# A change to a kernel

A Trainium2 kernel in raw Bass. Each change is traced through the code before it is run; then its result is given, and at the end why.

## The inputs

From the reference program:

~~~python
kernel_name = 'mk_adj_preln_d1_adj_r2_99bdff'
_drawn_inputs = setup_inputs
def setup_inputs(seed: int=0):
    np.random.seed(seed)
    _w = jnp.asarray
    def _rec_inputs():
        import jax
        import jax.numpy as jnp
        _gk = jax.random.key(seed)
        x = 7.22e-05 + 1 * jax.random.normal(jax.random.fold_in(_gk, 1), (16, 512, 512), jnp.float32)
        _a = jax.random.bernoulli(jax.random.fold_in(_gk, 2), 0.00390625, (16, 512, 512))
        _a = jnp.logical_or(_a, jnp.swapaxes(_a, -1, -2))
        _a = jnp.logical_or(_a, jnp.eye(512, dtype=bool))
        adj = _a.astype(jnp.int32)
        return (x, adj)
    x, adj = _rec_inputs()
    def _L0_gnn_setup():
        import jax, jax.numpy as jnp
        import numpy as np
        import math
        D_MODEL = 512
        N_HEADS = 16
        D_HEAD = D_MODEL // N_HEADS
        B, S = (4, 1024)
        key = jax.random.key(seed)
        ks = jax.random.split(key, 10)
        x = jax.random.normal(ks[0], (B, S, D_MODEL), dtype=jnp.float32)
        mask = jax.random.randint(ks[1], (B, S, S), 0, 2, dtype=jnp.int32)
        eye = jnp.eye(S, dtype=jnp.int32)[None]
        mask = jnp.maximum(mask, eye)
        std = 1.0 / math.sqrt(D_MODEL)
        Wq = jax.random.normal(ks[2], (D_MODEL, D_MODEL), dtype=jnp.float32) * std
        Wk = jax.random.normal(ks[3], (D_MODEL, D_MODEL), dtype=jnp.float32) * std
        Wv = jax.random.normal(ks[4], (D_MODEL, D_MODEL), dtype=jnp.float32) * std
        Wo = jax.random.normal(ks[5], (D_MODEL, D_MODEL), dtype=jnp.float32) * std
        bq = jnp.zeros((D_MODEL,), dtype=jnp.float32)
        bk = jnp.zeros((D_MODEL,), dtype=jnp.float32)
        bv = jnp.zeros((D_MODEL,), dtype=jnp.float32)
        bo = jnp.zeros((D_MODEL,), dtype=jnp.float32)
        return {'x': x, 'mask': mask, 'Wq': Wq, 'bq': bq, 'Wk': Wk, 'bk': bk, 'Wv': Wv, 'bv': bv, 'Wo': Wo, 'bo': bo}
    _L0_gnn_all = _L0_gnn_setup()
    _L0_gnn_in = {k: v for k, v in _L0_gnn_all.items() if k in ('Wq', 'bq', 'Wk', 'bk', 'Wv', 'bv', 'Wo', 'bo')}
    del _L0_gnn_all
    return {'x': x, 'adj': adj, 'L0_gnn_Wq': _L0_gnn_in['Wq'], 'L0_gnn_bq': _L0_gnn_in['bq'], 'L0_gnn_Wk': _L0_gnn_in['Wk'], 'L0_gnn_bk': _L0_gnn_in['bk'], 'L0_gnn_Wv': _L0_gnn_in['Wv'], 'L0_gnn_bv': _L0_gnn_in['bv'], 'L0_gnn_Wo': _L0_gnn_in['Wo'], 'L0_gnn_bo': _L0_gnn_in['bo']}
def setup_inputs(seed=0):
    import zlib
    import numpy as np
    out = dict(_drawn_inputs(seed))
    spreads = {'L0_gnn_bq': (0.0, 0.645),
     'L0_gnn_bk': (0.0, 0.8),
     'L0_gnn_bv': (0.0, 0.1),
     'L0_gnn_bo': (0.0, 0.1)}
    factors = {}
    for name, (base, spread) in spreads.items():
        noise = np.random.default_rng([zlib.crc32(name.encode()), seed]).standard_normal(out[name].shape)
        drawn = base * np.exp(spread * noise) if base else spread * noise
        out[name] = jnp.asarray(drawn.astype(out[name].dtype))
    for name, factor in factors.items():
        out[name] = (out[name] * factor).astype(out[name].dtype)
    return out
~~~

## The kernel

This version passes the check below. Parts that the changes do not touch are left out, as marked.

~~~python
from contextlib import ExitStack
import concourse.bass as bass
from concourse import mybir
ALU = mybir.AluOpType
ACT = mybir.ActivationFunctionType
F32 = mybir.dt.float32
F32R = mybir.dt.float32r
BF16 = mybir.dt.bfloat16
I32 = mybir.dt.int32
P = 128
HEADS = 16
GROUP = 4
NT = 4
# ... lines 14 to 19 stand in the diff
LN_EPS = 1e-5
STACK = 96
P_RING = 8
PRODUCTS_AT = {0: range(0, 4), 1: range(4, 8), 3: range(8, 12)}
ON_GPSIMD, LAST_ON_GPSIMD = (4, 5, 6, 12, 13, 14, 15), (4, 12)
# ... lines 25 to 34 stand in the diff
RING = []
for _u in range(SLOTS):
    _c = [x for x in TURNS.get(_u, ()) if x[0] == "c"]
    RING += _c + [("s", _u)] + [x for x in TURNS.get(_u, ()) if x not in _c]
LAST_OUT_AT = {20: (0, 0), 24: (0, 1), 37: (0, 2), 38: (0, 3), 39: (1, 0), 40: (1, 1), 41: (1, 2), 42: (1, 3), 50: (2, 0),
               52: (2, 1), 54: (2, 2), 56: (2, 3)}
O_HI_AT = {16: 0, 31: 1, 47: 2, 63: 3}
O_LO_AT = {17: 0, 32: 1, 48: 2, 63: 3}
C_AT = {4: (1, -1), 20: (2, -1), 36: (3, -1), 52: (0, 0)}
def attention_block(nc, x, adj, Wq, bq, Wk, bk, Wv, bv, Wo, bo, out):
    B, S, D = x.shape
    DH = D // HEADS
    SCALE = float(DH) ** -0.5
    assert S == NT * P and D == NT * P and DH * GROUP == P
    x_rows = x.rearrange("b (t p) d -> (b t) p d", p=P)
    adj_rows = adj.rearrange("b (t p) d -> (b t) p d", p=P)
    out_rows = out.rearrange("b (t p) d -> (b t) p d", p=P)
    with ExitStack() as ctx:
        def sb(name, shape, dt):
            return ctx.enter_context(nc.sbuf_tensor(name, shape, dt))
        def sem(name):
            return ctx.enter_context(nc.semaphore(name))
        w_hi = {n: sb(f"w{n}_hi", [P, NT, D], F32R) for n in "qkvo"}
        w_lo = {n: sb(f"w{n}_lo", [P, NT, D], F32R) for n in "qkvo"}
        hT_hi = sb("hT_hi", [P, NT, S], F32R)
        hT_lo = sb("hT_lo", [P, NT, S], F32R)
        q_stack = sb("q_stack", [STACK + 2, NT, GROUP, S], F32R)
        k_stack = sb("k_stack", [STACK + 2, NT, GROUP, S], F32R)
        v_sb = sb("v_sb", [P, 6, D], F32)
        oT_hi = sb("oT_hi", [P, NT, S], F32R)
        oT_lo = sb("oT_lo", [P, NT, S], F32R)
        x_tile = sb("x_tile", [P, NT, D], F32)
        adj_tile = sb("adj_tile", [P, S], I32)
        bias_q = sb("bias_q", [P, NT, S], BF16)
        bias_k = sb("bias_k", [P, NT // 2, S], BF16)
        keep_k = sb("keep_k", [P, NT // 2, S], I32)
# ... lines 71 to 73 left out
        y_tile = sb("y_tile", [P, 2, D], F32)
        cols = sb("cols", [P, 3 * NT + 1], F32)
        bq_col, bk_col, bv_col = (cols[:, NT * i:NT * i + NT] for i in range(3))
        minus_half = cols[:, 3 * NT:3 * NT + 1]
        bo_row = sb("bo_row", [P, D], F32)
# ... lines 79 to 82 left out
        rstd = sb("rstd", [P, 2, 1], F32)
        neg_max = sb("neg_max", [P, 2, 16], F32)
        exp_sum = sb("exp_sum", [P, 16], F32)
        c_all = sb("c_all", [P, 16], F32)
        c_parts = sb("c_parts", [P, 2, 16], F32R)
        c_rows = sb("c_rows", [32, P], F32R)
        ps1 = ctx.enter_context(nc.psum_tensor("ps1", [P, 3, S], F32))
# ... lines 90 to 105 stand in the diff
        c_in = sem("c_in")
        stats_done, aggr_done = sem("stats_done"), sem("aggr_done")
        var_done, rstd_done, norm_done = sem("var_done"), sem("rstd_done"), sem("norm_done")
        h_turned, h_hi_done, h_lo_done = sem("h_turned"), sem("h_hi_done"), sem("h_lo_done")
        bias_done = sem("bias_done")
        m_turned, bias_k_done, m_done = sem("m_turned"), sem("bias_k_done"), sem("m_done")
        qkv_done, out_done = sem("qkv_done"), sem("out_done")
        qk_hi_done, qk_lo_done = sem("qk_hi_done"), sem("qk_lo_done")
        v_done = sem("v_done")
        scores1, masked_max, exp1_done = sem("scores1"), sem("masked_max"), sem("exp1_done")
        ln_done, c_sum_done, c_hi_done, c_lo_done = sem("ln_done"), sem("c_sum_done"), sem("c_hi_done"), sem("c_lo_done")
        c_turned, c_rows_done = sem("c_turned"), sem("c_rows_done")
        scores2, exp2_done = sem("scores2"), sem("exp2_done")
        vector_masked, gpsimd_masked = sem("vector_masked"), sem("gpsimd_masked")
        pv_done, o_hi_done, o_lo_done = sem("pv_done"), sem("o_hi_done"), sem("o_lo_done")
        y_plus_bo, y_done = sem("y_plus_bo"), sem("y_done")
        w_staged = {"q": probs[:, 0:4, :], "k": probs[:, 4:8, :], "v": v_sb[:, 2:6, :], "o": probs[:, 0:4, :]}
        LAST = B - 1
        last_turn_bank = (B * len(RING) + RING.index(("c", 3, -1))) % 3
        last_out = [psP[:, 0, :], psP[:, 1, :]] + [ps1[:, i, :] for i in range(3) if i != last_turn_bank]
        def x_view(b, t):
# ... lines 127 to 142 stand in the diff
            return max(count, 0)
        def pass1(k, u):
            return (k, u - S1_AT) if u >= S1_AT else (k - 1, u + SLOTS - S1_AT)
        def bank1(k, item):
            return ps1[:, (k * len(RING) + RING.index(item)) % 3, :]
        def pass2(k, u):
            return (k, u - S2_AT) if u >= S2_AT else (k - 1, u + SLOTS - S2_AT)
# ... lines 150 to 158 left out
        def load_stack(queue, b, i, pieces=("hi0", "lo", "hi1")):
            if not have(b):
                return
            kind, g = QK_ORDER[i]
            stack = q_stack if kind == "q" else k_stack
            lo_row = 64 if kind == "q" else 32
            hi_rows = [r for r in (0, 32, 64) if r != lo_row]
            queue.wait_ge(scores2, due(64 * (b - 1) + 16 * (g + 1)))
            for piece in pieces:
                if piece == "lo":
                    queue.wait_ge(qk_lo_done, due(8 * b + i + 1))
                    row, part = lo_row, part_lo
                else:
                    queue.wait_ge(qk_hi_done, due(8 * b + i + 1))
                    row, part = hi_rows[int(piece[2])], part_hi
                for j in range(GROUP):
                    queue.dma_start(stack[row:row + 32, g, j, :].bitcast(F32),
                                    part[32 * j:32 * j + 32, i % 2, :].bitcast(F32)).then_inc(stack_in[kind], 16)
        def halves(b, g):
            return [slice(0, S // 2), slice(S // 2, S)] if (b, g) == (LAST, NT - 1) else [slice(0, S)]
# ... lines 179 to 183 left out
        def _(sp):
            def load_x(b, t):
                if have(b):
                    row = 4 * b + t
                    sp.wait_ge(h_turned, due(4 * (b - 1) + t + 1))
                    sp.dma_start(x_view(b, t), x_rows[bass.ds(row, 1)].rearrange("a p d -> (a p) d")
                                 ).then_inc(x_landed(b, t)[0], 16)
# ... lines 191 to 199 stand in the diff
                    if b == LAST and t >= 2:
                        sp.wait_ge(h_turned, 4 * B)
                    else:
                        sp.wait_ge(y_out[t % 2], due(16 * (2 * b + t // 2)))
                    sp.dma_start(y_view(b, t), x_rows[bass.ds(row, 1)].rearrange("a p d -> (a p) d")
                                 ).then_inc(last_y_in[t - 2] if b == LAST and t >= 2 else y_in[t % 2], 16)
            def store_y(b, t):
                if have(b):
                    row = 4 * b + t
                    sp.wait_ge(y_done, due(4 * b + t + 1))
                    sp.dma_start(out_rows[bass.ds(row, 1)].rearrange("a p d -> (a p) d"), y_view(b, t)
# ... lines 211 to 222 stand in the diff
                    if u in (48, 50) and k - 1 == LAST: load_y(LAST, (u - 44) // 2)
                    if u % 4 == 1:
# ... lines 225 to 249 stand in the diff
        @block.gpsimd
        def _(pool):
            nc.gpsimd.memset(ident[:], 0.0).then_inc(ident_done, 1)
            nc.gpsimd.memset(minus_half, -0.5).then_inc(ident_done, 1)
            pool.wait_ge(ident_done, 2)
            nc.gpsimd.affine_select(out=ident[:], in_=ident[:], compare_op=ALU.not_equal, fill=1.0, base=0,
                                    pattern=[[-1, P]], channel_multiplier=1).then_inc(ident_done, 1)
            def form_rstd(b, t):
                if have(b):
                    pool.wait_ge(aggr_done, due(4 * b + t + 1))
                    nc.gpsimd.tensor_scalar(mean_var[:, t % 2, 1:2], mean_var[:, t % 2, 1:2], LN_EPS, None, ALU.add
                                            ).then_inc(var_done, 1)
                    pool.wait_ge(var_done, due(4 * b + t + 1))
                    nc.gpsimd.tensor_tensor(rstd[:, t % 2, :], mean_var[:, t % 2, 1:2], minus_half, ALU.pow
                                            ).then_inc(rstd_done, 1)
            def add_bo(b, t):
                if have(b):
                    if b == LAST:
                        pool.wait_ge(c_lo_done, 4 * B)
                    if b == LAST and t >= 2:
                        pool.wait_ge(last_y_in[t - 2], 16)
                    else:
# ... lines 272 to 277 stand in the diff
                    pool.wait_ge(m_done, due(2 * b + kt // 2 + 1))
                pool.wait_ge(exp2_done, due(64 * b + n + 1))
                bits = probs[:, n % P_RING, :].bitcast(I32)
# ... lines 281 to 287 stand in the diff
                    if u == 8 and k - 2 != LAST: add_bo(k - 2, 2)
                    if u == 12 and k - 2 != LAST: add_bo(k - 2, 3)
# ... lines 290 to 308 stand in the diff
            def wait_stack_loaded(k, i):
                kind, n = QK_ORDER[i]
                if have(k):
                    act.wait_ge(stack_in[kind], due(192 * (4 * k + n + 1)))
            def load_c(b, g):
                if have(b):
                    act.wait_ge(c_rows_done, due(4 * b + g + 1))
                    for part in range(2):
# ... lines 317 to 345 stand in the diff
                        col = 4 * j + qt
                        act.wait_ge(masked_max, due(64 * b + n + 1))
                        if n % 16 == 0:
                            act.wait_ge(ln_done, due(4 * b + g))
                        item = bank1(k if u else k - 1, ("s", (u - 1) % SLOTS))
                        nc.scalar.activation(item, item, ACT.Exp, scale=-1.0,
                                             bias=neg_max[:, g % 2, col:col + 1],
                                             accum_out=exp_sum[:, col:col + 1]).then_inc(exp1_done, 1)
                        if n % 16 == 15:
                            act.wait_ge(exp1_done, due(64 * b + n + 1))
                            act.wait_ge(c_lo_done, due(4 * b + g))
                            nc.scalar.activation(c_all[:], exp_sum[:], ACT.Ln).then_inc(ln_done, 1)
                    if u in O_HI_AT and have(k - 1):
                        g = O_HI_AT[u]
# ... lines 360 to 365 stand in the diff
                    if u % 4 == 0:
                        T = (u // 4 - 1) % 16
                        kind, n, b = tile_at(k if u else k - 1, T) or (None, None, None)
                        if kind in ("q", "k"):
                            i = QK_ORDER.index((kind, n))
                            act.wait_ge(qkv_done, due(qkv_before(b, kind, n) + 1))
                            wait_stack_loaded(*((b, i - 2) if i >= 2 else (b - 1, i + 6)))
# ... lines 373 to 385 stand in the diff
                            act.wait_ge(pv_done, due(16 * b + n // 4 - 1))
                        act.wait_ge(scores2, due(64 * b + n + 1))
                        nc.scalar.activation(probs[:, n % P_RING, :], ps2[:, n % 2, :], ACT.Exp, scale=SCALE
                                             ).then_inc(exp2_done, 1)
                    for kind, n, rel in TURNS.get(u - 1, ()):
                        if kind == "c":
                            load_c(k + rel, n)
                    for kind, n, rel in TURNS.get(u, ()):
                        if kind == "h" and have(k):
# ... lines 395 to 397 left out
                            nc.scalar.activation(hT_hi[:, :, P * n:P * n + P], bank1(k, (kind, n, rel)).rearrange("p (t q) -> p t q", q=P),
                                                 ACT.Relu).then_inc(h_hi_done, 1)
                        if kind == "m" and have(k + rel):
# ... lines 401 to 404 left out
                            nc.scalar.activation(bias_k[:, n, :], turned[:, 0:S], ACT.Identity).then_inc(bias_k_done, 1)
                            act.wait_ge(gpsimd_masked, due(gpsimd_before(64 * (b - 1) + 48 + 8 * n + 8)))
                            nc.scalar.activation(keep_k[:, n, :], turned[:, S:2 * S], ACT.Identity,
                                                 scale=-1.0 / MASKED, bias=1.0).then_inc(m_done, 1)
            blocks(step, first=0)
        @block.vector
        def _(dve):
            def wait_stack_loaded(k, i):
                kind, n = QK_ORDER[i]
                if have(k):
                    dve.wait_ge(stack_in[kind], due(192 * (4 * k + n + 1)))
            def ln_stats(b, t):
                if have(b):
                    dve.wait_ge(*x_landed(b, t))
                    dve.wait_ge(aggr_done, due(4 * b + t))
                    nc.vector.bn_stats(stats[:], x_view(b, t)).then_inc(stats_done, 1)
                    dve.wait_ge(norm_done, due(4 * b + t - 1))
                    dve.wait_ge(stats_done, due(4 * b + t + 1))
                    nc.vector.bn_aggr(mean_var[:, t % 2, :], stats[:]).then_inc(aggr_done, 1)
            def normalise(b, t):
                if have(b):
                    dve.wait_ge(rstd_done, due(4 * b + t + 1))
                    nc.vector.tensor_scalar(x_view(b, t), x_view(b, t), mean_var[:, t % 2, 0:1],
                                            rstd[:, t % 2, :], ALU.subtract, ALU.mult).then_inc(norm_done, 1)
            def form_bias(b, t):
# ... lines 430 to 437 stand in the diff
                nc.vector.tensor_tensor(c_all[:], neg_max[:, g % 2, :], c_all[:], ALU.subtract).then_inc(c_sum_done, 1)
                dve.wait_ge(c_sum_done, due(4 * b + g + 1))
                dve.wait_ge(c_turned, due(4 * b + g))
                nc.vector.tensor_scalar(c_parts[:, 0, :], c_all[:], 1.0 / SCALE, None, ALU.mult).then_inc(c_hi_done, 1)
                dve.wait_ge(c_hi_done, due(4 * b + g + 1))
                nc.vector.scalar_tensor_tensor(out=c_parts[:, 1, :], in0=c_all[:], scalar=1.0 / SCALE,
                                               in1=c_parts[:, 0, :].bitcast(F32), op0=ALU.mult, op1=ALU.subtract
                                               ).then_inc(c_lo_done, 1)
            def take_turn(k, kind, n, rel):
# ... lines 447 to 449 left out
                if kind == "h":
                    dve.wait_ge(h_hi_done, due(4 * b + n + 1))
                    nc.vector.scalar_tensor_tensor(
                        out=hT_lo[:, :, P * n:P * n + P], in0=bank1(k, (kind, n, rel)).rearrange("p (t q) -> p t q", q=P), scalar=0.0,
                        in1=hT_hi[:, :, P * n:P * n + P].bitcast(F32), op0=ALU.max, op1=ALU.subtract
                    ).then_inc(h_lo_done, 1)
                elif kind == "c":
# ... lines 457 to 485 stand in the diff
                            take_turn(k, kind, n, rel)
                    b, n = pass1(k, u)
                    if have(b):
                        g, qt, j = n // 16, n % 16 // 4, n % 4
                        col = 4 * j + qt
                        if g == 0 and j == 0:
                            dve.wait_ge(bias_done, due(4 * b + qt + 1))
                        dve.wait_ge(scores1, due(64 * b + n + 1))
                        nc.vector.tensor_tensor_reduce(bank1(k, ("s", u)), bank1(k, ("s", u)), bias_q[:, qt, :], -SCALE, 3.0e38,
# ... lines 495 to 497 left out
                    if have(b) and not on_gpsimd(b, n):
                        kt = n % 16 // 4
                        if n < 16 and kt % 2 == 0:
                            dve.wait_ge(bias_k_done, due(2 * b + kt // 2 + 1))
                        elif n < 16:
                            dve.wait_ge(m_done, due(2 * b + kt // 2 + 1))
                        dve.wait_ge(exp2_done, due(64 * b + n + 1))
                        tile = probs[:, n % P_RING, :]
                        if kt % 2 == 0:
                            nc.vector.scalar_tensor_tensor(out=tile, in0=bias_k[:, kt // 2, :], scalar=-MASKED, in1=tile,
                                                           op0=ALU.add, op1=ALU.min).then_inc(vector_masked, 1)
                        else:
                            nc.vector.scalar_tensor_tensor(out=tile, in0=keep_k[:, kt // 2, :], scalar=-MASKED, in1=tile,
                                                           op0=ALU.mult, op1=ALU.min).then_inc(vector_masked, 1)
# ... lines 512 to 518 left out
                    if u in O_LO_AT and have(k - 1):
                        g = O_LO_AT[u]
                        for i, half in enumerate(halves(k - 1, g)):
                            dve.wait_ge(o_hi_done, due(4 * (k - 1) + g + 1 + i))
                            nc.vector.scalar_tensor_tensor(out=oT_lo[:, g, half], in0=psO[:, half], scalar=bv_col[:, g:g + 1],
                                                           in1=oT_hi[:, g, half].bitcast(F32), op0=ALU.add, op1=ALU.subtract
                                                           ).then_inc(o_lo_done, 1)
                    if u % 4 == 1 and u != 17 or u == 18:
                        T = (u // 4 - 1) % 16
                        done = tile_at(k if u >= 4 else k - 1, T)
                        if k - 2 == LAST and T < NT:
                            done = ("o", T, LAST)
                        kind, n, b = done or (None, None, None)
                        if kind == "o":
                            dve.wait_ge(out_done, due(4 * b + n + 1))
# ... lines 534 to 540 stand in the diff
                        elif kind in ("q", "k"):
                            i = QK_ORDER.index((kind, n))
                            dve.wait_ge(qk_hi_done, due(8 * b + i + 1))
                            bias = (bq_col if kind == "q" else bk_col)[:, n:n + 1]
                            wait_stack_loaded(*((b, i - 2) if i >= 2 else (b - 1, i + 6)))
# ... lines 546 to 558 stand in the diff
            def wait_tile_out(k, T):
                while tile_at(k, T) is None:
                    k, T = (k, T - 2) if T >= 2 else (k - 1, T + 14)
                    if k < 0:
                        return
                kind, n, b = tile_at(k, T)
                if kind == "o":
                    pe.wait_ge(y_done, due(4 * b + n + 1))
                elif kind == "v":
                    pe.wait_ge(v_done, due(4 * b + n + 1))
                else:
                    i = QK_ORDER.index((kind, n))
                    pe.wait_ge(qk_hi_done, due(8 * b + i + 1))
                    pe.wait_ge(qk_lo_done, due(8 * b + i + 1))
            def wait_bank1(k, item):
                at = k * len(RING) + RING.index(item) - 3
                while at >= 0:
                    kb, i = divmod(at, len(RING))
                    at -= 3
# ... lines 578 to 587 left out
                    if kind == "h":
                        pe.wait_ge(h_hi_done, due(4 * b + n + 1))
                        pe.wait_ge(h_lo_done, due(4 * b + n + 1))
                    elif kind == "m":
# ... lines 592 to 595 left out
            def three_products(acc, w_h, w_l, m_h, m_l, kt):
                nc.tensor.matmul(acc, w_h, m_h, start=(kt == 0), stop=False)
                nc.tensor.matmul(acc, w_h, m_l, start=False, stop=False)
                return nc.tensor.matmul(acc, w_l, m_h, start=False, stop=(kt == NT - 1))
            def project(k, u):
                T = u // 4
                if tile_at(k, T) is None or u % 4 not in PRODUCTS_AT:
                    return
                for i in PRODUCTS_AT[u % 4]:
                    product(k, T, i // 3, i % 3)
            def product(k, T, kt, i):
# ... lines 607 to 619 stand in the diff
                acc = psP[:, T % 2, :]
                rows = slice(P * n, P * n + P)
                if kind in "qk":
                    w_h, w_l, m_h, m_l = w_hi[kind][:, kt, rows], w_lo[kind][:, kt, rows], hT_hi[:, kt, :], hT_lo[:, kt, :]
                elif kind == "v":
                    w_h, w_l, m_h, m_l = hT_hi[:, kt, rows], hT_lo[:, kt, rows], w_hi["v"][:, kt, :], w_lo["v"][:, kt, :]
                else:
                    w_h, w_l, m_h, m_l = oT_hi[:, kt, rows], oT_lo[:, kt, rows], w_hi["o"][:, kt, :], w_lo["o"][:, kt, :]
                last = nc.tensor.matmul(acc, w_l if i == 2 else w_h, m_l if i == 1 else m_h,
                                        start=(kt == 0 and i == 0), stop=(kt == NT - 1 and i == 2))
                if kt == NT - 1 and i == 2:
                    last.then_inc(out_done if kind == "o" else qkv_done, 1)
            def turn(k, kind, n, rel):
# ... lines 633 to 637 left out
                if kind == "h":
                    pe.wait_ge(norm_done, due(4 * b + n + 1))
                    for t in range(NT):
                        last = nc.tensor.transpose(bank[:, P * t:P * t + P], x_view(b, n)[:, P * t:P * t + P], ident[:])
                    last.then_inc(h_turned, 1)
                elif kind == "m":
                    pe.wait_ge(bias_done, due(4 * b + 4))
                    for i in range(2 * NT):
                        key_tile, t = 2 * n + i // NT, i % NT
                        last = nc.tensor.transpose(bank[:, 64 * i:64 * i + 64].bitcast(BF16),
                                                   bias_q[:, t, P * key_tile:P * key_tile + P], ident_b)
# ... lines 649 to 653 left out
            def project_last(g, n):
                half = (g == NT - 1 and n >= 2)
# ... lines 656 to 659 left out
                elif g == 0:
                    pe.wait_ge(exp1_done, 64 * B)
                rows = slice(P * n, P * n + P)
                last = three_products(last_out[n], oT_hi[:, g, rows], oT_lo[:, g, rows], w_hi["o"][:, g, :], w_lo["o"][:, g, :], g)
                if g == NT - 1:
                    last.then_inc(out_done, 1)
            def step(k, parity):
                for u in range(SLOTS):
                    if k == B and u in LAST_OUT_AT:
# ... lines 669 to 675 stand in the diff
                    for kind, n, rel in TURNS.get(u, ()):
                        if kind == "c":
                            turn(k, kind, n, rel)
                    b, n = pass1(k, u)
                    if have(b):
                        g, qt, j = n // 16, n % 16 // 4, n % 4
# ... lines 682 to 684 left out
                        wait_bank1(k, ("s", u))
                        nc.tensor.matmul(bank1(k, ("s", u)), q_stack[0:STACK, g, j, P * qt:P * qt + P],
                                         k_stack[0:STACK, g, j, :], start=True, stop=True).then_inc(scores1, 1)
                    b, n = pass2(k, u)
                    if have(b):
                        g, kt, j = n // 16, n % 16 // 4, n % 4
# ... lines 691 to 697 stand in the diff
                                         start=True, stop=True).then_inc(scores2, 1)
                    project(k, u)
                    if u % 4 == 2 and have(k - 1):
                        b, n = k - 1, u // 4
                        g, kt = n // 4, n % 4
                        if kt == 0:
                            pe.wait_ge(o_hi_done, due(4 * b + g))
                            pe.wait_ge(o_lo_done, due(4 * b + g))
                        if g == 0:
                            pe.wait_ge(v_done, due(4 * b + kt + 1))
# ... lines 708 to 710 left out
                        for j in range(GROUP):
                            at = DH * (GROUP * g + j)
                            last = nc.tensor.matmul(psO[32 * j:32 * j + 32, :], v_sb[:, (4 * b + kt) % 6, at:at + DH],
                                                    probs[:, (4 * n + j) % P_RING, :], start=(kt == 0), stop=(kt == NT - 1))
                        last.then_inc(pv_done, 1)
# ... lines 716 to 736 left out
~~~

## The check

Each version is built for the chip and then run in the instruction-level simulator with its race detector on. The run must end, and the outputs must be finite and agree with the reference within bounds. A version can fail by a data race, a semaphore race, a deadlock, NaN or inf, wrong values, a read of memory that it has not written, or a refusal by the build. The simulator fills memory that was never written with NaN and refuses most reads of bytes that still belong to an earlier tile.

## Change 1, to the kernel above

~~~diff
--- before.py
+++ after.py
@@ -14,6 +14,8 @@
 SLOTS = 64
 S1_AT, S2_AT = 35, 60
 ADJ_AT = (17, 24, 30, 36)
+FIRST_BIAS_AT = (26, 29, 31, 33)
+FIRST_STATS_AT, FIRST_NORM_AT = (20, 22, 25, 28), (22, 25, 28, 30)
 BIAS_AT = (24, 30, 36, 46)
 STATS_AT, RSTD_AT, NORM_AT = (26, 35, 46, 55), (28, 37, 47, 56), (30, 43, 50, 60)
 MASKED = -2.0 ** 100
@@ -25,10 +27,7 @@
 TILES = ([("o", t) for t in range(4)]
          + [("q", 0), ("k", 0), ("v", 0), ("q", 1), ("k", 1), ("v", 1), ("q", 2), ("k", 2),
             ("v", 2), ("v", 3), ("q", 3), ("k", 3)])
-FIRST_TILES = [None, ("v", 0), ("v", 1), ("v", 2), ("q", 0), ("k", 0), ("v", 3), ("q", 1), ("k", 1), None, ("q", 2),
-               ("k", 2), None, None, ("q", 3), ("k", 3)]
 QKV_TILES = [x for x in TILES if x[0] != "o"]
-FIRST_QKV_TILES = [x for x in FIRST_TILES if x]
 QK_ORDER = [x for x in TILES if x[0] in "qk"]
 TURNS = {1: [("h", 0, 0)], 3: [("m", 1, -1)], 5: [("h", 1, 0)], 8: [("c", 1, -1)], 10: [("h", 2, 0)], 13: [("h", 3, 0)],
          24: [("c", 2, -1)], 40: [("c", 3, -1)], 53: [("m", 0, 0)], 56: [("c", 0, 0)]}
@@ -90,16 +89,16 @@
         ps2 = ctx.enter_context(nc.psum_tensor("ps2", [P, 2, S], F32))
         psP = ctx.enter_context(nc.psum_tensor("psP", [P, 2, S], F32))
         psO = ctx.enter_context(nc.psum_tensor("psO", [P, S], F32))
-        w_in = {n: sem(f"w{n}_in") for n in "qko"}
-        wv_in = [sem(f"wv_in{t}") for t in range(NT)]
+        w_in = {n: [sem(f"w{n}_in{h}") for h in range(2)] for n in "qkvo"}
         cols_in, cols_turned, cols_done = sem("cols_in"), sem("cols_turned"), sem("cols_done")
         bo_in, ones_done = sem("bo_in"), sem("ones_done")
         w_hi_done = {n: sem(f"w{n}_hi_done") for n in "qkvo"}
-        w_lo_done = {n: sem(f"w{n}_lo_done") for n in "qkvo"}
+        w_lo_done = {n: [sem(f"w{n}_lo_done{h}") for h in range(2)] for n in "qkvo"}
+        ones_set = sem("ones_set")
         last_y_in = [sem("last_y_in2"), sem("last_y_in3")]
         ident_done = sem("ident_done")
         x_in = [sem(f"x_in{t}") for t in range(NT)]
-        adj_in = sem("adj_in")
+        adj_in, first_adj_in = sem("adj_in"), [sem(f"first_adj_in{t}") for t in range(NT)]
         y_in = [sem("y_in0"), sem("y_in1")]
         y_out = [sem("y_out0"), sem("y_out1")]
         stack_in = {"q": sem("q_stack_in"), "k": sem("k_stack_in")}
@@ -127,16 +126,20 @@
             return x_tile[:, t, :]
         def x_landed(b, t):
             return x_in[t], 16 * (b + 1)
+        def adj_view(b, t):
+            if b == 0 and t > 0:
+                return keep_k[:, t - 1, :] if t < 3 else y_tile[:, 0, :].bitcast(I32)
+            return adj_tile[:]
+        def adj_landed(b, t):
+            return (adj_in, 16 * (4 * b + t - 3)) if b else (first_adj_in[t], 16)
         def y_view(b, t):
             return x_tile[:, t, :] if b == LAST and t >= 2 else y_tile[:, t % 2, :]
         def tile_at(k, T):
-            if k == 0:
-                return FIRST_TILES[T] and FIRST_TILES[T] + (0,)
             kind, n = TILES[T]
             b = k - 2 if kind == "o" else k
             return (kind, n, b) if have(b) and (kind != "o" or b != LAST) else None
         def qkv_before(b, kind, n):
-            return 12 * b + (QKV_TILES if b else FIRST_QKV_TILES).index((kind, n))
+            return 12 * b + QKV_TILES.index((kind, n))
         def have(b):
             return 0 <= b < B
         def due(count):
@@ -191,9 +194,10 @@
             def load_adj(b, t):
                 if have(b):
                     row = 4 * b + t
-                    sp.wait_ge(bias_done, due(4 * b + t))
-                    sp.dma_start(adj_tile[:], adj_rows[bass.ds(row, 1)].rearrange("a p d -> (a p) d")
-                                 ).then_inc(adj_in, 16)
+                    if b > 0:
+                        sp.wait_ge(bias_done, 4 * b + t)
+                    sp.dma_start(adj_view(b, t), adj_rows[bass.ds(row, 1)].rearrange("a p d -> (a p) d")
+                                 ).then_inc(adj_landed(b, t)[0], 16)
             def load_y(b, t):
                 if have(b):
                     row = 4 * b + t
@@ -211,12 +215,22 @@
                                  ).then_inc(y_out[t % 2], 16)
             def load_weight(n, w):
                 if n == "o":
-                    sp.wait_ge(w_lo_done["q"], 1)
-                sp.dma_start(w_staged[n], w.rearrange("(t p) d -> p t d", p=P)).then_inc(w_in[n], 16)
+                    sp.wait_ge(w_lo_done["q"][0], 1)
+                    sp.wait_ge(w_lo_done["q"][1], 1)
+                for h in range(2):
+                    sp.dma_start(w_staged[n][:, 2 * h:2 * h + 2, :], w.rearrange("(t p) d -> p t d", p=P)[:, 2 * h:2 * h + 2, :]
+                                 ).then_inc(w_in[n][h], 16)
+            def load_ones(g):
+                sp.wait_ge(ones_set, 1)
+                sp.dma_start(k_stack[STACK:STACK + 2, g].bitcast(F32), oT_hi[0:2].bitcast(F32)).then_inc(ones_done, 16)
             def step(k, parity):
                 for u in range(SLOTS):
                     if u in (12, 14, 16, 18) and k > 0: load_x(k + 1, (u - 12) // 2)
-                    if u in ADJ_AT and (k or u != ADJ_AT[0]): load_adj(k, ADJ_AT.index(u))
+                    if u in ADJ_AT and k: load_adj(k, ADJ_AT.index(u))
+                    if k == 0 and u == 38: load_weight("o", Wo)
+                    if k == 0 and u == 44:
+                        sp.dma_start(bo_row[:], bo.rearrange("(a d) -> a d", a=1).to_broadcast([P, D])).then_inc(bo_in, 16)
+                    if k == 0 and u in (46, 48, 50, 52): load_ones((u - 46) // 2)
                     if u < 20 and u % 4 == 1 and u >= 5: store_y(k - 2, (u - 5) // 4)
                     if u in (7, 11) and k - 2 != LAST: load_y(k - 2, (u + 1) // 4)
                     if u in (44, 46): load_y(k - 1, (u - 44) // 2)
@@ -225,25 +239,18 @@
                         done = tile_at(k, u // 4 - 1) if u >= 4 else tile_at(k - 1, 15)
                         if done and done[0] in "qk" and done != ("k", 0, 0):
                             load_stack(sp, done[2], QK_ORDER.index(done[:2]))
-                        if done == ("k", 0, 0):
-                            load_stack(sp, 0, QK_ORDER.index(("k", 0)), ("lo",))
-            load_x(0, 0)
-            load_x(0, 1)
             for t in range(NT):
-                sp.dma_start(w_staged["v"][:, t, :], Wv.rearrange("(t p) d -> p t d", p=P)[:, t, :]).then_inc(wv_in[t], 16)
-            load_x(0, 2)
-            load_x(0, 3)
+                load_x(0, t)
+            load_weight("q", Wq)
+            load_weight("k", Wk)
             for i, vector in enumerate((bq, bk, bv)):
                 sp.dma_start(c_rows[NT * i:NT * i + NT, :].bitcast(F32), vector.rearrange("(t p) -> t p", p=P)).then_inc(cols_in, 16)
-            load_weight("q", Wq)
-            load_weight("k", Wk)
-            sp.dma_start(bo_row[:], bo.rearrange("(a d) -> a d", a=1).to_broadcast([P, D])).then_inc(bo_in, 16)
+            load_weight("v", Wv)
             load_adj(0, 0)
-            load_x(1, 0)
-            load_x(1, 1)
-            load_weight("o", Wo)
-            load_x(1, 2)
-            load_x(1, 3)
+            for t in range(NT):
+                load_x(1, t)
+            for t in range(1, NT):
+                load_adj(0, t)
             blocks(step, first=0)
             for s in y_out:
                 sp.wait_ge(s, 16 * 2 * B)
@@ -272,6 +279,12 @@
                         pool.wait_ge(y_in[t % 2], due(16 * (2 * b + t // 2 + 1)))
                     nc.gpsimd.tensor_tensor(y_view(b, t), y_view(b, t), bo_row[:], ALU.add
                                             ).then_inc(y_plus_bo, 1)
+            def split_lo(n):
+                for h in range(2) if n == "o" else (1,):
+                    pool.wait_ge(w_hi_done[n], h + 1)
+                    part = slice(2 * h, 2 * h + 2)
+                    nc.gpsimd.tensor_tensor(w_lo[n][:, part, :], w_staged[n][:, part, :], w_hi[n][:, part, :].bitcast(F32), ALU.subtract
+                                            ).then_inc(w_lo_done[n][h], 1)
             def mask(b, n):
                 kt = n % 16 // 4
                 if n < 16 and n % 4 == 0:
@@ -281,7 +294,11 @@
                 nc.gpsimd.tensor_tensor(bits, bits, keep_k[:, kt // 2, :], ALU.mult).then_inc(gpsimd_masked, 1)
             def step(k, parity):
                 for u in range(SLOTS):
-                    if u in RSTD_AT: form_rstd(k + 1, RSTD_AT.index(u))
+                    if k == 0 and u in (8, 14): split_lo("q" if u == 8 else "k")
+                    if k == 0 and u == 46: split_lo("o")
+                    at = RSTD_AT if k else FIRST_STATS_AT
+                    if u in at: form_rstd(k + 1, at.index(u))
+                    if k == 1 and u == 46: pool.wait_ge(bo_in, 16)
                     b, n = pass2(k, u)
                     if have(b) and on_gpsimd(b, n):
                         mask(b, n)
@@ -290,19 +307,12 @@
                     if u == 46: add_bo(k - 1, 0)
                     if u == 54: add_bo(k - 1, 1)
                     if u in (54, 55) and k - 1 == LAST: add_bo(LAST, u - 52)
-            def set_ones(g):
-                pool.wait_ge(ones_done, due(g))
-                nc.gpsimd.memset(k_stack[STACK:STACK + 2, g].bitcast(F32), 1.0).then_inc(ones_done, 1)
             pool.wait_ge(ident_done, 3)
-            set_ones(0)
-            pool.wait_ge(ones_done, 1)
+            nc.gpsimd.memset(oT_hi[0:2].bitcast(F32), 1.0).then_inc(ones_set, 1)
+            pool.wait_ge(ones_set, 1)
             for t in range(NT):
                 form_rstd(0, t)
             pool.wait_ge(rstd_done, 4)
-            for g in range(1, NT):
-                set_ones(g)
-            pool.wait_ge(ones_done, NT)
-            pool.wait_ge(bo_in, 16)
             blocks(step, first=0)
         @block.scalar
         def _(act):
@@ -317,29 +327,25 @@
                         act.dma_start(q_stack[STACK + part:STACK + part + 1, g, :, :].rearrange("a j (t q) -> a (j t) q", q=P).bitcast(F32),
                                       c_rows[16 * part:16 * part + 16, :].bitcast(F32)).then_inc(c_in, 16)
             nc.scalar.preload_act_table_set("natural_log_exp_and_others")
-            def split_weight(n):
-                act.wait_ge(w_in[n], 16)
-                nc.scalar.activation(w_hi[n][:], w_staged[n], ACT.Identity).then_inc(w_hi_done[n], 1)
-            def split_wv(t):
-                act.wait_ge(wv_in[t], 16)
-                nc.scalar.activation(w_hi["v"][:, t, :], w_staged["v"][:, t, :], ACT.Identity).then_inc(w_hi_done["v"], 1)
+            def split_weight(n, h):
+                act.wait_ge(w_in[n][h], 16)
+                part = slice(2 * h, 2 * h + 2)
+                nc.scalar.activation(w_hi[n][:, part, :], w_staged[n][:, part, :], ACT.Identity).then_inc(w_hi_done[n], 1)
             def step(k, parity):
                 for u in range(SLOTS):
                     if k == 0:
-                        if u in (0, 2):
-                            split_wv(u)
-                            split_wv(u + 1)
-                        if u == 3:
+                        if u in (0, 2): split_weight("q", u // 2)
+                        if u in (14, 15): split_weight("k", u - 14)
+                        if u in (16, 17): split_weight("v", u - 16)
+                        if u == 18:
                             act.wait_ge(cols_turned, 1)
                             nc.scalar.activation(cols[:, 0:3 * NT], ps2[:, 0, 0:3 * NT], ACT.Identity).then_inc(cols_done, 1)
-                        if u == 9: split_weight("q")
-                        if u == 14: split_weight("k")
-                        if u == 16:
                             act.wait_ge(cols_done, 1)
-                        if u == 30: split_weight("o")
+                        if u in (42, 44): split_weight("o", (u - 42) // 2)
                         if u == 59:
-                            act.wait_ge(w_lo_done["k"], 1)
-                            act.wait_ge(w_lo_done["o"], 1)
+                            for n in "ko":
+                                act.wait_ge(w_lo_done[n][0], 1)
+                                act.wait_ge(w_lo_done[n][1], 1)
                     b, n = pass1(k, u - 1) if u else pass1(k - 1, SLOTS - 1)
                     if have(b):
                         g, qt, j = n // 16, n % 16 // 4, n % 4
@@ -360,6 +366,8 @@
                         act.wait_ge(pv_done, due(16 * (k - 1) + 4 * g + 4))
                         if g == 0:
                             act.wait_ge(out_done, due(4 * (k - 1)))
+                        if k == 1 and g == 0:
+                            act.wait_ge(ones_done, 16 * NT)
                         for i, half in enumerate(halves(k - 1, g)):
                             act.wait_ge(o_lo_done, due(4 * (k - 1) + g + i))
                             nc.scalar.activation(oT_hi[:, g, half], psO[:, half], ACT.Identity, bias=bv_col[:, g:g + 1]).then_inc(o_hi_done, 1)
@@ -373,13 +381,11 @@
                             bias = (bq_col if kind == "q" else bk_col)[:, n:n + 1]
                             nc.scalar.activation(part_hi[:, i % 2, :], psP[:, T % 2, :], ACT.Identity, bias=bias).then_inc(qk_hi_done, 1)
                             if (kind, n, b) == ("k", 0, 0):
-                                load_stack(act, 0, QK_ORDER.index(("k", 0)), ("hi0",))
-                        elif kind == "v" and not (b > 0 and n >= 2):
+                                load_stack(act, 0, QK_ORDER.index(("k", 0)))
+                        elif kind == "v" and b > 0 and n < 2:
                             act.wait_ge(qkv_done, due(qkv_before(b, kind, n) + 1))
-                            act.wait_ge(pv_done, due(16 * (b - 1) + (12 + n - 1 if n >= 2 else 0)))
+                            act.wait_ge(pv_done, due(16 * (b - 1)))
                             nc.scalar.activation(v_sb[:, (4 * b + n) % 6, :], psP[:, T % 2, :], ACT.Identity).then_inc(v_done, 1)
-                            if (n, b) == (3, 0):
-                                load_stack(act, 0, QK_ORDER.index(("k", 0)), ("hi1",))
                     b, n = pass2(k, u)
                     if have(b):
                         if n % 4 == 0:
@@ -430,8 +436,8 @@
                 if have(b):
                     dve.wait_ge(m_turned, due(2 * b))
                     dve.wait_ge(masked_max, due(64 * (b - 1) + 48 + 4 * t + 4))
-                    dve.wait_ge(adj_in, due(16 * (4 * b + t + 1)))
-                    nc.vector.tensor_scalar(bias_q[:, t, :], adj_tile[:], 0.0, MASKED, ALU.is_equal, ALU.mult
+                    dve.wait_ge(*adj_landed(b, t))
+                    nc.vector.tensor_scalar(bias_q[:, t, :], adj_view(b, t), 0.0, MASKED, ALU.is_equal, ALU.mult
                                             ).then_inc(bias_done, 1)
             def form_c(b, g):
                 dve.wait_ge(ln_done, due(4 * b + g + 1))
@@ -457,29 +463,20 @@
                     dve.wait_ge(c_turned, due(4 * b + n + 1))
                     dve.wait_ge(c_in, due(32 * (4 * b + n)))
                     nc.vector.tensor_copy(c_rows[:], bank1(k, (kind, n, rel))[0:32, 0:P]).then_inc(c_rows_done, 1)
-            def split_weight(n):
-                dve.wait_ge(w_hi_done[n], 1)
-                nc.vector.tensor_tensor(w_lo[n][:], w_staged[n], w_hi[n][:].bitcast(F32), ALU.subtract).then_inc(w_lo_done[n], 1)
-            def split_wv(t):
-                dve.wait_ge(w_hi_done["v"], t + 1)
-                nc.vector.tensor_tensor(w_lo["v"][:, t, :], w_staged["v"][:, t, :], w_hi["v"][:, t, :].bitcast(F32), ALU.subtract
-                                        ).then_inc(w_lo_done["v"], 1)
+            def split_lo(n, h):
+                dve.wait_ge(w_hi_done[n], h + 1)
+                part = slice(2 * h, 2 * h + 2)
+                nc.vector.tensor_tensor(w_lo[n][:, part, :], w_staged[n][:, part, :], w_hi[n][:, part, :].bitcast(F32), ALU.subtract
+                                        ).then_inc(w_lo_done[n][h], 1)
             def step(k, parity):
                 for u in range(SLOTS):
                     if k == 0:
-                        if u in (1, 3):
-                            split_wv(u - 1)
-                            split_wv(u)
-                        if u == 3:
-                            ln_stats(0, 2)
-                            ln_stats(0, 3)
-                        if u == 7:
-                            normalise(0, 2)
-                            normalise(0, 3)
-                        if u == 12: split_weight("q")
-                        if u == 15: split_weight("k")
-                        if u == 31: split_weight("o")
-                        if u == 16:
+                        if u == 3: normalise(0, 2)
+                        if u == 7: normalise(0, 3)
+                        if u == 15: split_lo("q", 0)
+                        if u == 16: split_lo("k", 0)
+                        if u in (18, 19): split_lo("v", u - 18)
+                        if u == 20:
                             dve.wait_ge(cols_done, 1)
                     for kind, n, rel in TURNS.get(u, ()):
                         if kind == "c":
@@ -534,7 +531,7 @@
                             dve.wait_ge(y_plus_bo, due(4 * b + n + 1))
                             nc.vector.tensor_tensor(y_view(b, n), last_out[n] if b == LAST else psP[:, T % 2, :], y_view(b, n), ALU.add
                                                     ).then_inc(y_done, 1)
-                        elif kind == "v" and b > 0 and n >= 2:
+                        elif kind == "v" and (b == 0 or n >= 2):
                             dve.wait_ge(qkv_done, due(qkv_before(b, kind, n) + 1))
                             dve.wait_ge(pv_done, due(16 * (b - 1) + 12 + n - 1))
                             nc.vector.tensor_copy(v_sb[:, (4 * b + n) % 6, :], psP[:, T % 2, :]).then_inc(v_done, 1)
@@ -546,13 +543,18 @@
                             nc.vector.scalar_tensor_tensor(out=part_lo[:, i % 2, :], in0=psP[:, T % 2, :], scalar=bias,
                                                            in1=part_hi[:, i % 2, :].bitcast(F32), op0=ALU.add, op1=ALU.subtract
                                                            ).then_inc(qk_lo_done, 1)
-                    if u in BIAS_AT: form_bias(k, BIAS_AT.index(u))
-                    if u in STATS_AT: ln_stats(k + 1, STATS_AT.index(u))
-                    if u in NORM_AT: normalise(k + 1, NORM_AT.index(u))
+                    at = BIAS_AT if k else FIRST_BIAS_AT
+                    if u in at: form_bias(k, at.index(u))
+                    at = STATS_AT if k else FIRST_STATS_AT
+                    if u in at: ln_stats(k + 1, at.index(u))
+                    at = NORM_AT if k else FIRST_NORM_AT
+                    if u in at: normalise(k + 1, at.index(u))
             ln_stats(0, 0)
             ln_stats(0, 1)
             normalise(0, 0)
+            ln_stats(0, 2)
             normalise(0, 1)
+            ln_stats(0, 3)
             blocks(step, first=0)
         @block.tensor
         def _(pe):
@@ -607,13 +609,11 @@
                 kind, n, b = tile_at(k, T)
                 if kt == 0 and i == 0:
                     wait_tile_out(*((k, T - 2) if T >= 2 else (k - 1, T + 14)))
-                    if T == 4 or k == 0 and kind == "v":
-                        pe.wait_ge(h_hi_done, due(4 * b + (4 if T == 4 else n + 1)))
-                        pe.wait_ge(h_lo_done, due(4 * b + (4 if T == 4 else n + 1)))
-                    if k == 0 and n == 0 and kind in "qk" or b == 0 and T == 0:
-                        pe.wait_ge(w_lo_done[kind], 1)
-                if i == 0 and k == 0 and n == 0 and kind == "v":
-                    pe.wait_ge(w_lo_done["v"], kt + 1)
+                    if T == 4:
+                        pe.wait_ge(h_hi_done, due(4 * b + 4))
+                        pe.wait_ge(h_lo_done, due(4 * b + 4))
+                if i == 0 and b == 0 and n == 0 and kt % 2 == 0:
+                    pe.wait_ge(w_lo_done[kind][kt // 2], 1)
                 if i == 0 and T == 0 and kind == "o":
                     pe.wait_ge(o_hi_done, due(4 * b + kt + 1))
                     pe.wait_ge(o_lo_done, due(4 * b + kt + 1))
@@ -669,7 +669,7 @@
                         project_last(*LAST_OUT_AT[u])
                     if k == B + 1 and u < NT:
                         project_last(NT - 1, u)
-                    if k == 0 and u == 2:
+                    if k == 0 and u == 14:
                         pe.wait_ge(cols_in, 48)
                         nc.tensor.transpose(ps2[:, 0, 0:3 * NT], c_rows[0:3 * NT, :].bitcast(F32), ident[0:3 * NT, 0:3 * NT]
                                             ).then_inc(cols_turned, 1)
@@ -691,7 +691,7 @@
                         if n % 16 == 0:
                             pe.wait_ge(c_in, due(32 * (4 * b + g + 1)))
                         if b == 0 and n == 0:
-                            pe.wait_ge(ones_done, 4)
+                            pe.wait_ge(ones_done, 16 * NT)
                             pe.wait_ge(cols_done, 1)
                         pe.wait_ge(exp2_done, due(64 * b + n - 1))
                         nc.tensor.matmul(ps2[:, n % 2, :], k_stack[:, g, j, P * kt:P * kt + P], q_stack[:, g, j, :],
~~~

### Trace

**1. The diff, hunk by hunk.**
- Constants: `FIRST_BIAS_AT`, `FIRST_STATS_AT` and `FIRST_NORM_AT` are added. `FIRST_TILES` and `FIRST_QKV_TILES` go, so block 0 uses `TILES`.
- Semaphores: `w_in` and `w_lo_done` become two per weight; `ones_set` and `first_adj_in[4]` are new.
- Helpers: `adj_view` and `adj_landed` put block 0's adj tiles 1, 2 and 3 in `keep_k[:,0]`, `keep_k[:,1]` and `y_tile[:,0]`.
- SP: halved weight loads, `load_ones` from `oT_hi[0:2]`, Wo at u=38, bo at u=44, and a new prologue order.
- GpSimd: `split_lo`, new rstd slots for k=0, a later `bo_in` wait, and a memset of `oT_hi[0:2]`.
- ScalarE: half splits at new slots, a `ones_done` wait, the whole k0 stack load; v of block 0 leaves.
- VectorE: half lo splits, v of block 0, moved stats and norms.
- TensorE: waits per weight half, cols transpose at u=14, `ones_done` at 64.

**2. Tile order for k=0.** `tile_at(0,T)` for T=0..3 asks `have(-2)`, which is None. T=4 is q0, then k0, v0, q1, k1, v1, q2, k2, v2, v3, q3, k3 at T=15. `qkv_before(0,...)` indexes `QKV_TILES`, which is the same order. The first product, T=4 at u=16, calls `wait_tile_out(0,2)`, which walks 2, 0, then k=-1 and returns. It then waits for 4 of `h_hi_done` and `h_lo_done`; those turns stand at u=1, 5, 10 and 13. Later v tiles need no own h wait, since the same queue passed T=4.

**3. Weights before use.** For q0 the product at kt=0 waits `w_lo_done["q"][0]` and at kt=2 waits `[1]`. Half 0 is VectorE's `split_lo("q", 0)` at u=15; half 1 is GpSimd's at its u=8. The expression `range(2) if n == "o" else (1,)` gives (1,) for q and k. For k: VectorE u=16 and GpSimd u=14. For v: VectorE u=18 and 19. For o: both halves on GpSimd at u=46. All eight halves have exactly one writer. Each lo waits `w_hi_done[n]` at h+1, and one ScalarE queue raises that twice in order; the Trainium skill's PSUM page calls that queue strict FIFO.

**4. Does staging get overwritten early?** Wo lands on `probs[:,0:4]` after both `w_lo_done["q"]` waits, and each lo implies its hi read. Exp writes `probs` from u=60; ScalarE at u=59 waits k and o, both halves. Wv is staged in `v_sb` slots 2 to 5. Block 0's v2 writes slot 2 at T=12; VectorE first waits `qkv_done`, which follows PE's wait on both v halves at v0, and those follow the ScalarE reads. Block 1's v0 and v1 write slots 4 and 5 on ScalarE, behind the same chain.

**5. Could v_done be raised out of order by two engines?** VectorE raises 1 to 4 for block 0, ScalarE 5 and 6, VectorE 7 and 8. T=15 of k=0 waits `v_done` 4 through `wait_tile_out`, and ScalarE's fifth comes only after block 1's product. The increments are ordered.

**6. Adjacency buffers.** `load_adj(0,0..3)` each have their own semaphore, and `form_bias(0,t)` waits 16 on it. `keep_k` is next written by ScalarE in the m turn at k=0, u=53, behind PE's `bias_done` 4, so VectorE's reads are over. `y_tile[:,0]` is next written by `load_y(0,0)` at k=1, u=44, whose `y_out` wait is 0. Is VectorE's read of adj 3 ordered before it? SP at k=1, u=17 ran `load_adj(1,0)` with `sp.wait_ge(bias_done, 4)`, earlier on that sequencer. That wait closes it. For b=1, t=0 `adj_landed` gives 16*(4+0-3)=16, the first `adj_in` increment; t=1 gives 32. Each later load waits for the preceding bias, so counts do not mix. Bias at u=26, 29, 31 and 33 precedes scores at u=35.

**7. Layer norm order.** VectorE prologue: stats 0, stats 1, norm 0, stats 2 (wants `norm_done` 1), norm 1, stats 3 (wants 2). GpSimd's four `form_rstd(0,t)` need only these. Norms 2 and 3 at u=3 and u=7 precede the turns at u=10 and 13. Block 1: stats at 20, 22, 25, 28 and norms at 22, 25, 28, 30. Stats t=2 at u=25 wants `norm_done` 5, from norm 0 at u=22. Stats t=3 at u=28 wants 6, from u=25. The rstd pairs are therefore reused after their readers.

**8. Ones.** `memset(oT_hi[0:2])` raises `ones_set`; SP waits it and copies [2,4,512] to `k_stack[96:98, g]`, also [2,4,512]. Four DMAs bring `ones_done` to 64, waited at its total by PE before the first pass-2 product (u=60). Pass 1 reads rows 0 to 95 only, so the copy meets no reader. `oT_hi` is first rewritten by ScalarE at k=1, u=16, g=0, after the added `ones_done` wait for 64.

**9. Columns and bo.** The transpose at u=14 waits `cols_in` 48, three DMAs. ScalarE copies at u=18, then waits `cols_done`; its first bias use is q0 at u=20. VectorE waits at u=20 and first reads `bq_col` at u=21. PE's first other write of `ps2` waits `cols_done`. `bo_in` is waited at k=1, u=46, printed above `add_bo(0,0)`.

**10. Can the queues lock?** SP loads every weight but o, and cols, before `load_x(1,t)` waits `h_turned` 1 to 4; PE reaches those by u=13 without later SP work. ScalarE at u=24 issues the whole k0 stack and waits `qk_lo_done` 2. VectorE raises that at u=25; its earlier waits are the rstd of block 1 (GpSimd u=20) and `qk_hi_done`, raised just before the DMA calls. GpSimd u=14 needs ScalarE u=15. SP skips ("k",0,0), so `stack_in["k"]` gets 192 once. ScalarE u=42 needs SP u=38, and SP until u=37 needs only tiles through k1, finished near u=36. GpSimd u=46 needs ScalarE u=44; ScalarE u=59 needs GpSimd u=46. No cycle appears.

**11. Operands.** The new GpSimd subtract reads and writes SBUF only, with an F32R output; the Trainium skill bars that engine from PSUM. VectorE's v copy reads PSUM as one input. The diff adds about ten semaphores and no SBUF tensor.

**12. Weighing.** No fault was found. The riskiest new access is block 0's adj 3 in `y_tile[:,0]`, reused by `load_y(0,0)` with no wait of its own; `sp.wait_ge(bias_done, 4 * b + t)` at k=1, u=17 orders it. Left unseen are omitted waits, among them those before `hT` reuse, and the body of `blocks`. The forecast is that the version passes.

Verdict before the run: it passes the check (chance of passing: 84 in 100).

### Result

The version passed the check.

## Why change 1 passed

A near version failed with a semaphore race:

~~~text
SemaphoreRace: DVE (I-9857) waits for semaphore $133 adj_in >= 32, which can be met by SP (I-78) (incremented it to 32) and also by SP (I-80) (incremented it to 64): on hardware the wait may pass after either.
~~~

From that version to this one:

~~~diff
--- before.py
+++ after.py
@@ -99,5 +99,5 @@
         ident_done = sem("ident_done")
         x_in = [sem(f"x_in{t}") for t in range(NT)]
-        adj_in = sem("adj_in")
+        adj_in, first_adj_in = sem("adj_in"), [sem(f"first_adj_in{t}") for t in range(NT)]
         y_in = [sem("y_in0"), sem("y_in1")]
         y_out = [sem("y_out0"), sem("y_out1")]
@@ -131,4 +131,6 @@
                 return keep_k[:, t - 1, :] if t < 3 else y_tile[:, 0, :].bitcast(I32)
             return adj_tile[:]
+        def adj_landed(b, t):
+            return (adj_in, 16 * (4 * b + t - 3)) if b else (first_adj_in[t], 16)
         def y_view(b, t):
             return x_tile[:, t, :] if b == LAST and t >= 2 else y_tile[:, t % 2, :]
@@ -196,5 +198,5 @@
                         sp.wait_ge(bias_done, 4 * b + t)
                     sp.dma_start(adj_view(b, t), adj_rows[bass.ds(row, 1)].rearrange("a p d -> (a p) d")
-                                 ).then_inc(adj_in, 16)
+                                 ).then_inc(adj_landed(b, t)[0], 16)
             def load_y(b, t):
                 if have(b):
@@ -435,5 +437,5 @@
                     dve.wait_ge(m_turned, due(2 * b))
                     dve.wait_ge(masked_max, due(64 * (b - 1) + 48 + 4 * t + 4))
-                    dve.wait_ge(adj_in, due(16 * (4 * b + t + 1)))
+                    dve.wait_ge(*adj_landed(b, t))
                     nc.vector.tensor_scalar(bias_q[:, t, :], adj_view(b, t), 0.0, MASKED, ALU.is_equal, ALU.mult
                                             ).then_inc(bias_done, 1)
~~~

Block 0's four adjacency tiles go to four buffers, and `if b > 0:` lets SP issue all four loads without waiting on `bias_done`, so they can be in flight together. Issue order on SP does not fix which loads' increments make up a partial count on a shared semaphore.

The near version counted them all on `adj_in`, and `form_bias(0, 1)` waited for `16 * (4 * b + t + 1)`, which is 32. The message says that wait can be met by I-78, taking the count to 32, and by I-80, taking it to 64. These are likely the block 0 loads of tiles 1 and 3. A total of 32 does not say which tiles landed. The rule is in the message, and the Trainium skill's DMA page agrees: two DMAs in flight on one semaphore can satisfy a wait early, and it advises one semaphore per in-flight slot.

Here `adj_landed` returns `(first_adj_in[t], 16)` for block 0: one load, one increment of 16 and one wait per semaphore. From block 1 on, `sp.wait_ge(bias_done, 4 * b + t)` holds each load until the previous tile's bias is formed. So `adj_in` has one load outstanding, and `16 * (4 * b + t - 3)` gives 16 for (1, 0) and 32 for (1, 1).

The same SP wait, at 4 for block 1, also orders block 0's read of `y_tile[:, 0]` before `load_y(0, 0)`.

On a chip. No chip run of this version is shown, and a pass in the simulator leaves that open.

The trace in hindsight. The forecast was right. Step 6 decided it: "each have their own semaphore" and the later counts of 16 and 32 close the near version's race. Step 12 ranked the `y_tile` reuse as riskiest instead; step 6 had closed that too.

Step 10 is false in "its earlier waits are the rstd of block 1 (GpSimd u=20) and `qk_hi_done`". VectorE also waits before u=25 on `w_hi_done`, `cols_done`, `h_hi_done` and `x_landed(1, 0)`, among others. Those come from work that needs no later `qk_lo_done`, so the conclusion stands.

The pass settles the doubts about the omitted waits in the simulator only; step 12 said it had not seen them.

To carry over. When a change lets several DMA loads that used to be chained be in flight together, check that each has its own semaphore, or that every increment which a wait on a shared one does not count is ordered after that wait or after the increments it counted.
